# Attention values step: heads packed in pairs into 32-row PSUM blocks, with a new V layout, half-size copy and two transposes instead of four

A Trainium2 kernel in raw Bass, reviewed for correctness before it was run.

## The reference

~~~python
import numpy as np
import jax
import jax.numpy as jnp
def _softmax(x, axis=-1):
    return jax.nn.softmax(x, axis=axis)
def _gelu(x):
    return jax.nn.gelu(x, approximate=True)
def _silu(x):
    return jax.nn.silu(x)
def _sigmoid(x):
    return jax.nn.sigmoid(x)
def _layernorm(x, axis=-1, eps=1e-05):
    m = jnp.mean(x, axis=axis, keepdims=True)
    v = jnp.var(x, axis=axis, keepdims=True)
    return (x - m) / jnp.sqrt(v + eps)
def _scatter_add(tgt, idx, src, axis=0):
    return tgt.at[idx].add(src)
def _segment_sum(src, seg, n):
    return jax.ops.segment_sum(src, seg, n)
kernel_name = 'mk_decoder_preln_d1_seqx_r8_5a46d4'
def setup_inputs(seed: int=0):
    np.random.seed(seed)
    _w = jnp.asarray
    def _rec_inputs():
        import jax
        import jax.numpy as jnp
        _rk = jax.random.key(seed)
        x = 0.0002417 + 0.9998 * jax.random.normal(jax.random.fold_in(_rk, 1), (32, 128, 128), jnp.float32)
        _lenS = 128 - jax.random.randint(jax.random.fold_in(_rk, 7), (32,), 0, max(1, 128 // 4) + 1, jnp.int32)
        _lenS2 = 128 - jax.random.randint(jax.random.fold_in(_rk, 8), (32,), 0, max(1, 128 // 4) + 1, jnp.int32)
        _ctx_1024P = jax.random.normal(jax.random.fold_in(_rk, 11), (32, 16, 128), jnp.float32)
        _ctx_1024c = jax.random.dirichlet(jax.random.fold_in(_rk, 511), 0.3 * jnp.ones((16,), jnp.float32), (32, 128))
        _ctx_1024t = jnp.einsum('bsk,bkd->bsd', _ctx_1024c, _ctx_1024P)
        _ctx_1024t = _ctx_1024t * jax.lax.rsqrt(jnp.mean(jnp.square(_ctx_1024t)) + 1e-12) * 0.953939
        ctx_1024 = 7.22013e-05 + 1.00017 * (_ctx_1024t + 0.3 * jax.random.normal(jax.random.fold_in(_rk, 611), (32, 128, 128), jnp.float32))
        return (x, ctx_1024)
    x, ctx_1024 = _rec_inputs()
    def _L0_attn_setup():
        import jax, jax.numpy as jnp
        import numpy as np
        import math
        B, T, C = (2, 256, 128)
        NH = 16
        HD = C // NH
        def _rope_factor(T, d, dtype):
            theta = 1.0 / 10000.0 ** (2.0 * jnp.arange(0, d // 2, dtype=jnp.float32) / d)
            seq = jnp.arange(1, T + 1, dtype=jnp.float32)
            ang = jnp.einsum('n,d->nd', seq, theta)
            ang = jnp.concatenate([ang, ang], axis=-1)
            return (jnp.cos(ang) + jnp.sin(ang)).astype(dtype)
        key = jax.random.key(seed)
        ks = jax.random.split(key, 5)
        s = 0.02
        return {'x': jax.random.normal(ks[0], (B, T, C), dtype=jnp.float32), 'W_attn': jax.random.normal(ks[1], (3 * C, C), dtype=jnp.float32) * s, 'b_attn': jax.random.normal(ks[2], (3 * C,), dtype=jnp.float32) * s, 'W_proj': jax.random.normal(ks[3], (C, C), dtype=jnp.float32) * s, 'b_proj': jax.random.normal(ks[4], (C,), dtype=jnp.float32) * s}
    _L0_attn_all = _L0_attn_setup()
    _L0_attn_in = {k: v for k, v in _L0_attn_all.items() if k in ('W_attn', 'b_attn', 'W_proj', 'b_proj')}
    del _L0_attn_all
    def _L0_xattn_setup():
        import jax, jax.numpy as jnp
        import numpy as np
        D_MODEL = 128
        B, S = (4, 256)
        key = jax.random.key(seed)
        ks = jax.random.split(key, 10)
        s = 1.0 / np.sqrt(D_MODEL)
        return {'k': jax.random.normal(ks[0], (B, S, D_MODEL), jnp.float32), 'v': jax.random.normal(ks[1], (B, S, D_MODEL), jnp.float32), 'q': jax.random.normal(ks[2], (B, S, D_MODEL), jnp.float32), 'Wk': jax.random.normal(ks[3], (D_MODEL, D_MODEL), jnp.float32) * s, 'Wv': jax.random.normal(ks[4], (D_MODEL, D_MODEL), jnp.float32) * s, 'bv': jnp.zeros((D_MODEL,), jnp.float32), 'Wq': jax.random.normal(ks[5], (D_MODEL, D_MODEL), jnp.float32) * s, 'bq': jnp.zeros((D_MODEL,), jnp.float32), 'Wo': jax.random.normal(ks[6], (D_MODEL, D_MODEL), jnp.float32) * s, 'bo': jnp.zeros((D_MODEL,), jnp.float32)}
    _L0_xattn_all = _L0_xattn_setup()
    _L0_xattn_in = {k: v for k, v in _L0_xattn_all.items() if k in ('Wk', 'Wv', 'bv', 'Wq', 'bq', 'Wo', 'bo')}
    del _L0_xattn_all
    def _L0_ffn_setup():
        import jax, jax.numpy as jnp
        import numpy as np
        B, S, D, F, E, K = (4, 256, 128, 256, 8, 2)
        key = jax.random.key(seed)
        ks = jax.random.split(key, 9)
        sc = 0.02
        return {'hidden_states': jax.random.normal(ks[0], (B, S, D), jnp.float32), 'router_w': jax.random.normal(ks[1], (E, D), jnp.float32) * sc, 'w_gate': jax.random.normal(ks[2], (E, D, F), jnp.float32) * sc, 'w_up': jax.random.normal(ks[3], (E, D, F), jnp.float32) * sc, 'w_down': jax.random.normal(ks[4], (E, F, D), jnp.float32) * sc, 'sw_gate': jax.random.normal(ks[5], (D, F), jnp.float32) * sc, 'sw_up': jax.random.normal(ks[6], (D, F), jnp.float32) * sc, 'sw_down': jax.random.normal(ks[7], (F, D), jnp.float32) * sc, 'gate_w': jax.random.normal(ks[8], (1, D), jnp.float32) * sc}
    _L0_ffn_all = _L0_ffn_setup()
    _L0_ffn_in = {k: v for k, v in _L0_ffn_all.items() if k in ('router_w', 'w_gate', 'w_up', 'w_down', 'sw_gate', 'sw_up', 'sw_down', 'gate_w')}
    del _L0_ffn_all
    return {'x': x, 'ctx_1024': ctx_1024, 'L0_attn_W_attn': _L0_attn_in['W_attn'], 'L0_attn_b_attn': _L0_attn_in['b_attn'], 'L0_attn_W_proj': _L0_attn_in['W_proj'], 'L0_attn_b_proj': _L0_attn_in['b_proj'], 'L0_xattn_Wk': _L0_xattn_in['Wk'], 'L0_xattn_Wv': _L0_xattn_in['Wv'], 'L0_xattn_bv': _L0_xattn_in['bv'], 'L0_xattn_Wq': _L0_xattn_in['Wq'], 'L0_xattn_bq': _L0_xattn_in['bq'], 'L0_xattn_Wo': _L0_xattn_in['Wo'], 'L0_xattn_bo': _L0_xattn_in['bo'], 'L0_ffn_router_w': _L0_ffn_in['router_w'], 'L0_ffn_w_gate': _L0_ffn_in['w_gate'], 'L0_ffn_w_up': _L0_ffn_in['w_up'], 'L0_ffn_w_down': _L0_ffn_in['w_down'], 'L0_ffn_sw_gate': _L0_ffn_in['sw_gate'], 'L0_ffn_sw_up': _L0_ffn_in['sw_up'], 'L0_ffn_sw_down': _L0_ffn_in['sw_down'], 'L0_ffn_gate_w': _L0_ffn_in['gate_w']}
def reference(x, ctx_1024, L0_attn_W_attn, L0_attn_b_attn, L0_attn_W_proj, L0_attn_b_proj, L0_xattn_Wk, L0_xattn_Wv, L0_xattn_bv, L0_xattn_Wq, L0_xattn_bq, L0_xattn_Wo, L0_xattn_bo, L0_ffn_router_w, L0_ffn_w_gate, L0_ffn_w_up, L0_ffn_w_down, L0_ffn_sw_gate, L0_ffn_sw_up, L0_ffn_sw_down, L0_ffn_gate_w):
    import jax
    import jax.numpy as jnp
    def _L0_attn_ref(x, W_attn, b_attn, W_proj, b_proj):
        import jax, jax.numpy as jnp
        import numpy as np
        import math
        B, T, C = (2, 256, 128)
        NH = 16
        HD = C // NH
        def _rope_factor(T, d, dtype):
            theta = 1.0 / 10000.0 ** (2.0 * jnp.arange(0, d // 2, dtype=jnp.float32) / d)
            seq = jnp.arange(1, T + 1, dtype=jnp.float32)
            ang = jnp.einsum('n,d->nd', seq, theta)
            ang = jnp.concatenate([ang, ang], axis=-1)
            return (jnp.cos(ang) + jnp.sin(ang)).astype(dtype)
        Bs, Ts, Cs = x.shape
        qkv = x @ W_attn.T + b_attn
        q, k, v = jnp.split(qkv, 3, axis=-1)
        def to_heads(t):
            return t.reshape(Bs, Ts, NH, HD).transpose(0, 2, 1, 3)
        q, k, v = (to_heads(q), to_heads(k), to_heads(v))
        f = _rope_factor(Ts, HD, x.dtype)
        q = q * f
        k = k * f
        att = jnp.einsum('bhqd,bhkd->bhqk', q, k) * (1.0 / math.sqrt(HD))
        causal = jnp.tril(jnp.ones((Ts, Ts), dtype=bool))
        att = jnp.where(causal, att, jnp.finfo(att.dtype).min)
        att = jax.nn.softmax(att, axis=-1)
        y = jnp.einsum('bhqk,bhkd->bhqd', att, v)
        y = y.transpose(0, 2, 1, 3).reshape(Bs, Ts, Cs)
        y = y @ W_proj.T + b_proj
        return y
    def _L0_xattn_ref(k, v, q, Wk, Wv, bv, Wq, bq, Wo, bo):
        import jax, jax.numpy as jnp
        import numpy as np
        D_MODEL = 128
        B, S = (4, 256)
        kp = jnp.einsum('bsd,ed->bse', k, Wk)
        vp = jnp.einsum('bsd,ed->bse', v, Wv) + bv
        qp = jnp.einsum('bsd,ed->bse', q, Wq) + bq
        scale = 1.0 / jnp.sqrt(jnp.float32(kp.shape[-1]))
        scores = jnp.einsum('bqd,bkd->bqk', qp, kp) * scale
        probs = jax.nn.softmax(scores, axis=-1)
        ctx = jnp.einsum('bqk,bkd->bqd', probs, vp)
        return jnp.einsum('bqd,ed->bqe', ctx, Wo) + bo
    def _L0_ffn_ref(hidden_states, router_w, w_gate, w_up, w_down, sw_gate, sw_up, sw_down, gate_w):
        import jax, jax.numpy as jnp
        import numpy as np
        B, S, D, F, E, K = (4, 256, 128, 256, 8, 2)
        bsz, seq_len, d = hidden_states.shape
        x = hidden_states.reshape(-1, d)
        T = x.shape[0]
        n_exp = router_w.shape[0]
        logits = x @ router_w.T
        probs = jax.nn.softmax(logits, axis=-1)
        rw, sel = jax.lax.top_k(probs, K)
        cw = jnp.zeros((T, n_exp), x.dtype).at[jnp.arange(T)[:, None], sel].set(rw)
        g = jnp.einsum('td,edf->etf', x, w_gate)
        u = jnp.einsum('td,edf->etf', x, w_up)
        h = jax.nn.silu(g) * u
        y = jnp.einsum('etf,efd->etd', h, w_down)
        moe_out = jnp.einsum('te,etd->td', cw, y)
        shared = jax.nn.silu(x @ sw_gate) * (x @ sw_up) @ sw_down
        gate = jax.nn.sigmoid(x @ gate_w.T)
        out = moe_out + gate * shared
        return out.reshape(bsz, seq_len, d)
    x = x + _L0_attn_ref(_layernorm(x, axis=-1), L0_attn_W_attn, L0_attn_b_attn, L0_attn_W_proj, L0_attn_b_proj)
    x = x + _L0_xattn_ref(ctx_1024, ctx_1024, _layernorm(x, axis=-1), L0_xattn_Wk, L0_xattn_Wv, L0_xattn_bv, L0_xattn_Wq, L0_xattn_bq, L0_xattn_Wo, L0_xattn_bo)
    x = x + _L0_ffn_ref(_layernorm(x, axis=-1), L0_ffn_router_w, L0_ffn_w_gate, L0_ffn_w_up, L0_ffn_w_down, L0_ffn_sw_gate, L0_ffn_sw_up, L0_ffn_sw_down, L0_ffn_gate_w)
    return x
_drawn_inputs = setup_inputs
def setup_inputs(seed=0):
    import zlib
    import numpy as np
    out = dict(_drawn_inputs(seed))
    spreads = {'L0_xattn_bv': (0.0, 0.1), 'L0_xattn_bq': (0.0, 0.338), 'L0_xattn_bo': (0.0, 0.1)}
    factors = {'L0_attn_W_attn': 5.984,
     'L0_attn_b_attn': 8.0,
     'L0_attn_W_proj': 5.41,
     'L0_attn_b_proj': 3.11,
     'L0_ffn_router_w': 8.0,
     'L0_ffn_w_gate': 8.0,
     'L0_ffn_w_up': 8.0,
     'L0_ffn_w_down': 8.0,
     'L0_ffn_sw_gate': 8.0,
     'L0_ffn_sw_up': 8.0,
     'L0_ffn_sw_down': 8.0,
     'L0_ffn_gate_w': 8.0}
    for name, (base, spread) in spreads.items():
        noise = np.random.default_rng([zlib.crc32(name.encode()), seed]).standard_normal(out[name].shape)
        drawn = base * np.exp(spread * noise) if base else spread * noise
        out[name] = jnp.asarray(drawn.astype(out[name].dtype))
    for name, factor in factors.items():
        out[name] = (out[name] * factor).astype(out[name].dtype)
    return out
~~~

## The kernel before

This version passed the check below.

Parts that the change does not touch are left out, as marked.

~~~python
from contextlib import ExitStack
import concourse.bass as bass
from concourse import mybir
fp32 = mybir.dt.float32
fp32r = mybir.dt.float32r
bf16 = mybir.dt.bfloat16
u32 = mybir.dt.uint32
ALU = mybir.AluOpType
ACT = mybir.ActivationFunctionType
AX = mybir.AxisListType
B = 32
T = 128
C = 128
NH = 16
HD = C // NH
GB = 4
NG = B // GB
HJ = 4
NJ = NH // HJ
HR = 3 * HD
KR = HJ * HR
VW = 32
E = 8
FF = 256
NE = E + 1
FT = FF // 128
EPS = 1e-5
QSCALE = HD ** -0.5
XSCALE = C ** -0.5
MASKED = -3.0e38
HIDDEN = -1.0e30
REG = B * T + T
TILES = 2 * B + E - 1
SPARE = E - 1
XROWS = E * REG + SPARE * T
TRASH = 2 * B * T
RW = 132
RK = 33
AHEAD = 3
XL = 12
ORDER = {
# ... lines 42 to 123 left out
LATE = {"weights": NJ, "split": 2, "gate_up": 1}
GROUP_STAGES = ("norm_x_stats", "rstd_x", "norm_x", "turn_x", "project", "route", "ranks")
ENTRIES = [entry for entries in ORDER.values() for entry in entries]
FIRST_SLOT = -max(ahead for _, ahead, _, _ in ENTRIES)
END_SLOT = B - min(ahead for name, ahead, _, _ in ENTRIES if name not in LATE)
# ... lines 129 to 134 left out
SCORE_BANKS = 4
SLOT = [(0, 0, 512), (1, 0, 512), (2, 0, 512), (3, 0, 512)]
ROUTE_CONSTS = 4 + 2 * E + 4
CONSTS = 15
FIRST_CONSTS = 4
STORES = 2
W_LOADS = 15
BANK = {"turn_xprobs": 2, "turn_x": 3, "turn_y": 2, "xproject": 0, "attn_out": 3, "values": 3, "xscores": 1, "turn_ffn": 3, "xout": 2, "turn_max": 2, "project_v": 2, "tall_sums": 1, "router": 0, "turn_x2": 0, "ranks": 3, "project": (3, 1)}
# ... lines 143 to 152 left out
FILL, FILLS = bank_fills()
# ... lines 154 to 156 left out
BURSTS, BURST = bursts()
def score_bank(item, j):
    return (NJ * BURST[item] + j) % SCORE_BANKS
def build(nc, x, ctx_in, W_attn, b_attn, W_proj, b_proj, Wk, Wv, bv, Wq, bq, Wo, bo, router_w,
          w_gate, w_up, w_down, sw_gate, sw_up, sw_down, gate_w, rope, lo_sign, out):
    ctx = ExitStack()
    with ctx:
        def sb(name, shape, dt=fp32):
            return ctx.enter_context(nc.sbuf_tensor(name, shape, dt))
        def sem(name):
            return ctx.enter_context(nc.semaphore(name))
        res = sb("res", [T, B, C])
        x3T = sb("x3T", [C, B * T])
        xn1 = sb("xn1", [T, GB, C])
        xT = sb("xT", [C, 2, GB * T])
        qk = sb("qk", [128, 2, 2, GB * T])
        max_row = sb("max_row", [128, 2, HJ * T], fp32r)
        one_row4 = sb("one_row4", [128, T], fp32r)
        xe = sb("xe", [128, 2, 4, T], fp32r)
        wide = sb("wide", [128, 2 * E * 2 * FF], fp32r)
        k_heads = wide[:, 0:2 * HJ * GB * T].bitcast(fp32).rearrange("p (g i t) -> p g i t", g=2, i=HJ)
        q_heads = wide[:, 2 * HJ * GB * T:].bitcast(fp32).rearrange("p (g i t) -> p g i t", g=2, i=HJ)
        wgu_hi = wide[:, 0:E * 2 * FF].rearrange("p (e f) -> p e f", e=E)
        wgu_lo = wide[:, E * 2 * FF:].rearrange("p (e f) -> p e f", e=E)
        s_copy = sb("s_copy", [T, 2, HJ * T])
        negmax = sb("negmax", [T, 2, NH])
        max_rows = sb("max_rows", [NH, T], fp32r)
        probs = sb("probs", [T, 2, NH, T])
        vst = sb("vst", [T, GB, NH, VW])
        x1 = sb("x1", [T, 4, C])
        x1b = sb("x1b", [T, 4, C])
        yu = sb("yu", [T, NJ * T])
        xT_hi = sb("xT_hi", [C, 2, GB * T], fp32r)
        xT_lo = sb("xT_lo", [C, 2, GB * T], fp32r)
        ysum = sb("ysum", [T, NH])
        yn = sb("yn", [T, C])
        ynT = sb("ynT", [C, T])
        xn2 = sb("xn2", [T, C])
        ctx_t = sb("ctx_t", [T, 4, C])
        xcT = sb("xcT", [C, 2, 2, T])
        qa = sb("qa", [C, T])
        cm = sb("cm", [T, 2, C])
        xneg = sb("xneg", [T, 1])
        xsum = sb("xsum", [T, 2, 1])
        xinv = sb("xinv", [T, 1])
        xprobs = sb("xprobs", [T, T])
        xprobsT = sb("xprobsT", [T, T])
        xrow = sb("xrow", [T, 2, 2, GB, RW])
        xrow_i = xrow[:].bitcast(u32)
        st1 = sb("st1", [T, GB, 6]); mv1 = sb("mv1", [T, GB, 2]); ln1 = sb("ln1", [T, GB]); rs1 = sb("rs1", [T, GB])
# ... lines 207 to 220 left out
        posu = sb("posu", [T, 2, 2, GB], u32)
        wgs_hi = sb("wgs_hi", [128, 2 * FF], fp32r)
        wgs_lo = sb("wgs_lo", [128, 2 * FF], fp32r)
        tri16 = sb("tri16", [128, 128], bf16)
        ones16 = sb("ones16", [128, 128], bf16)
# ... lines 226 to 230 left out
        padpos = sb("padpos", [T, E], u32)
        ident = sb("ident", [128, 128])
        ident16 = sb("ident16", [128, 128], bf16)
        causal = sb("causal", [T, 2, 4, T], bf16)
# ... lines 235 to 240 left out
        brow = sb("brow", [1, 2, C])
        rope4 = sb("rope4", [HD // 2, 2, T])
        rope_rows = sb("rope_rows", [HD // 2, 128])
        one_row = sb("one_row", [1, 128])
        wqk = sb("wqk", [C, 2, C])
# ... lines 246 to 248 left out
        wM = sb("wM", [C, C])
        bqA = sb("bqA", [C, 1])
        bias1 = sb("bias1", [T, C])
        bias2 = sb("bias2", [T, C])
        wd = sb("wd", [128, NE, FT, C])
        flat = probs[:].rearrange("p r h t -> p (r h t)")
        raw = flat[:, 0:12 * C].rearrange("p (k c) -> p k c", c=C)
        wa = raw[:, 0:3, :]
        wsq = raw[:, 3:8, :]
        bcol = raw[:, 8:10, :]
        h_all = flat[:, 0:2 * FT * 512].rearrange("p (r f t) -> p r f t", r=2, f=FT)
        silu = flat[:, 2 * FT * 512:3 * FT * 512].rearrange("p (f t) -> p f t", f=FT)
        kcol = sb("kcol", [T, 1])
        ids = sb("ids", [T, 1], u32)
        ramps = sb("ramps", [T, 32], u32)
        wgs_raw = flat[:, 3072:3072 + 2 * FF]
        ramp32 = sb("ramp32", [T, 32])
        ypair = x3T[:].rearrange("p (b c) -> p b c", b=B)
        wgu_raw = [m[:, 0:4 * 2 * FF].rearrange("p (e f) -> p e f", e=4) for m in (vst[:].rearrange("p u h v -> p (u h v)"), flat)]
        xload = sb("xload", [T, XL, RW])
        xload_i = xload[:].bitcast(u32)
        padrow = sb("padrow", [T, E + SPARE, RW])
        padrow_i = padrow[:].bitcast(u32)
        xe_hi = xe[:, 0]
        xe_lo = xe[:, 1]
        yload = wide[:, 0:B * 2 * C].bitcast(fp32).rearrange("p (b r) -> p b r", b=B)
        vflat = vst[:].rearrange("p u h v -> p (u h v)")
        xsilu = vflat[:, 0:768].rearrange("p (n f) -> p n f", n=3)
        xh = vflat[:, 768:1536].rearrange("p (n f) -> p n f", n=3)
        xhT = flat[:, 3 * FT * 512:3 * FT * 512 + 768].rearrange("p (n f) -> p n f", n=3)
        ybuf = ctx_t
        cmp32 = vflat[:, 1536:1536 + E * 32].rearrange("p (e k) -> p e k", e=E)
        xs = nc.dram_tensor("xs", (XROWS, RW), fp32).ap()
        ys = nc.dram_tensor("ys", (TRASH + (E + SPARE) * T, C), fp32).ap()
        SC = [ctx.enter_context(nc.psum_tensor(f"ps_scores{i}", [T, 512], fp32)) for i in range(SCORE_BANKS)]
        PS, PT = SC[0:2], SC[2:4]
        PM = [ctx.enter_context(nc.psum_tensor(f"ps_shared{i}", [T, 512], fp32)) for i in range(8 - SCORE_BANKS)] + SC[4:]
        x_in = [sem("x_in0"), sem("x_in1")]
        w_in = sem("w_in"); wd_in = sem("wd_in"); wgu_in = [sem("wgu_in0"), sem("wgu_in1")]
        ctx_loaded = [sem(f"ctx_loaded{i}") for i in range(4)]
        out_written = sem("out_written")
        filled = [sem(f"bank_filled{i}") for i in range(len(SLOT))]
        drained = [sem(f"bank_drained{i}") for i in range(len(SLOT))]
        set_filled = [sem(f"set_filled{i}") for i in range(4)]; set_drained = [sem(f"set_drained{i}") for i in range(4)]
        const_ready = sem("const_ready"); arranged = sem("arranged"); pool_step = sem("pool_step"); setup_done = sem("setup_done")
# ... lines 294 to 365 left out
        def _(sp):
# ... lines 367 to 374 left out
            sp.dma_start(rows[:, 2:4, :], b_attn[0:2 * C].rearrange("(a k n) -> a k n", a=1, k=2)).then_inc(w_in, 16)
            sp.dma_start(rope4[:], rope[0:HD // 2]).then_inc(w_in, 16)
            sp.dma_start(res[:, GB:B, :], x[GB:B].rearrange("b t c -> t b c")).then_inc(x_in[1], 16)
            for u in range(4):
# ... lines 379 to 382 left out
            for k, m in enumerate((sw_gate, sw_up)):
                sp.dma_start(wgs_raw[:, k * FF:(k + 1) * FF], m).then_inc(wgs_in, 16)
            def turn_x2(b):
                if b + 4 >= B:
# ... lines 387 to 390 left out
            def project(g, n):
# ... lines 392 to 396 left out
                for i in range(HJ):
                    sp.dma_start(heads[i:128:HJ, g % 2, i, :], qk[i:128:HJ, g % 2, 1 - n, :]).then_inc(placed[g % 2], 16)
            def turn_max(b):
                w.bank_read(("turn_max", b))
# ... lines 401 to 405 left out
            for e in range(E):
                for k, m in enumerate((w_gate[e], w_up[e])):
                    sp.dma_start(wgu_raw[e // 4][:, e % 4, k * FF:(k + 1) * FF], m).then_inc(wgu_in[e // 4], 16)
            sp.wait_ge(pad_ready, 2)
            for j in range(SPARE):
# ... lines 411 to 438 left out
        def _(pool):
# ... lines 440 to 445 left out
            def norm_x_rows(g):
# ... lines 447 to 451 left out
                pool.tensor_tensor(xn1[:], xn1[:], rs1[:].rearrange("p (u a) -> p u a", a=1).broadcast_to([T, GB, C]), ALU.mult)\
                    .then_inc(x_normed, 1)
            def const(ins):
                consts[0] += 1
                ins.then_inc(const_ready, 1)
                pool.wait_ge(const_ready, consts[0])
            consts = [0]
            def diagonal(m):
                const(pool.memset(m[:], 0.0))
                const(pool.affine_select(out=m[:], in_=m[:], compare_op=ALU.not_equal, fill=1.0, base=0,
                                         pattern=[[-1, 128]], channel_multiplier=1))
            diagonal(ident)
            const(pool.memset(eps[:], EPS))
            const(pool.memset(one_row[:], 1.0))
            assert consts[0] == FIRST_CONSTS
            diagonal(ident16)
            const(pool.memset(causal[:], 0.0))
            for j in range(4):
                r = slice(32 * j, 32 * (j + 1))
                const(pool.affine_select(out=causal[r, 0], in_=causal[r, 0], compare_op=ALU.is_ge, fill=MASKED, base=0,
                                         pattern=[[32, 4], [-1, T]], channel_multiplier=1))
                const(pool.affine_select(out=causal[r, 1], in_=causal[r, 1], compare_op=ALU.is_ge, fill=HIDDEN, base=0,
                                         pattern=[[-32, 4], [1, T]], channel_multiplier=-1))
            assert consts[0] == CONSTS
            norm_x_rows(0)
            const(pool.memset(vst[:], 0.0))
            const(pool.memset(vst[:, :, :, HD:HD + 1], 1.0))
            assert consts[0] == CONSTS + STORES
            pool.memset(one_row4[:].bitcast(fp32), 1.0).then_inc(ones_set, 1)
            pool.wait_ge(ones_set, 1)
            const(pool.memset(tri16[:], 1.0))
            const(pool.affine_select(out=tri16[:], in_=tri16[:], compare_op=ALU.is_gt, fill=0.0, base=0,
                                     pattern=[[1, 128]], channel_multiplier=-1))
            const(pool.memset(ones16[:], 1.0))
            const(pool.memset(xrow[:, :, :, :, C + 2:RW], 0.0))
            for e in range(E):
                const(pool.memset(eoff[:, e:e + 1], float(e * REG)))
                const(pool.memset(iota8[:, e:e + 1], float(e)))
            const(pool.memset(cum[:, 0, 0, :], 0.0))
            const(pool.iota(rowid[:], pattern=[[1, 2], [2 * T, GB]], base=0, channel_multiplier=2))
            const(pool.iota(ids[:], pattern=[[0, 1]], base=0, channel_multiplier=1))
            pool.iota(ramps[:], pattern=[[128, 32]], base=0, channel_multiplier=0).then_inc(const_ready, 1)
            def norm_x(g):
                if g > 0:
                    norm_x_rows(g)
# ... lines 497 to 528 left out
        def _(pe):
# ... lines 530 to 532 left out
            for k in range(3):
                pe.transpose(PM[0][:, k * C:(k + 1) * C], wa[:, k, :], ident[:])
            pe.transpose(PM[0][:, 3 * C:4 * C], wsq[:, 0, :], ident[:]).then_inc(set_filled[0], 1)
            pe.transpose(PM[1][:, 0:C], wsq[:, 4, :], ident[:])
            pe.transpose(PM[1][:, C:C + NE], wr[:], ident[0:NE, 0:NE])
            pe.wait_ge(arranged, 2)
            for k in range(2):
                mm = pe.matmul(PM[1][:, 2 * C + k:2 * C + k + 1], brow[:, k, :], one_row[:, 0:1], start=True, stop=True)
            mm.then_inc(set_filled[1], 1)
            pe.matmul(PM[2][:, 0:C], wsq[:, 3, :], wsq[:, 1, :], start=True, stop=True)
            pe.matmul(PM[2][:, C:C + 1], wsq[:, 1, :], cols[:, 2:3], start=True, stop=True)
            pe.matmul(PM[2][:, 2 * C:4 * C], rope_rows[:], rope4[:].rearrange("p k t -> p (k t)"), start=True, stop=True).then_inc(set_filled[2], 1)
            pe.wait_ge(set_drained[0], 1)
            pe.wait_ge(set_drained[1], 1)
# ... lines 547 to 550 left out
            pe.matmul(PM[3][:, 2 * C:3 * C], bcol[:, 1, :], woT[:], start=True, stop=False)
            pe.matmul(PM[3][:, 2 * C:3 * C], one_row[:], rows[:, 1, :], start=False, stop=True).then_inc(set_filled[3], 1)
            def turn_x(g):
                bank = w.bank_free(("turn_x", g))
                w.ge(x_normed, g + 1)
                for u in range(GB):
                    mm = pe.transpose(bank[:, u * T:(u + 1) * T], xn1[:, u, :], ident[:])
                mm.then_inc(put_bank(("turn_x", g)), 1)
            def project(g, n):
                bank = w.bank_free(("project", g, n))
                w.bank_read(("turn_x", g))
                if g == 0 and n == 0:
                    pe.wait_ge(setup_done, 1)
                pe.matmul(bank[:], wqk[:, 1 - n, :], xT[:, g % 2, :], start=True, stop=True).then_inc(put_bank(("project", g, n)), 1)
            def project_v(b):
                bank = w.bank_free(("project_v", b))
# ... lines 567 to 571 left out
            def scores(b):
                g, ts = b // GB, slice(b % GB * T, (b % GB + 1) * T)
                bank = w.scores_free(("scores", b))
                pe.wait_ge(k_placed[g % 2], 16 * HJ * (g // 2 + 1))
                w.bank_read(("project", g, 1))
                for j in range(NJ):
# ... lines 578 to 581 left out
                for j in range(NJ):
                    r = slice(32 * j, 32 * (j + 1))
                    for a in range(4):
                        keys = T - 32 * a
                        mm = pe.matmul(bank[j][32 * a:32 * (a + 1), :].rearrange("p (i t) -> p i t", i=HJ)[:, :, 32 * a:], ident16[r, r],
                                       causal[r, 0, a, 32 * a:].rearrange("p (i t) -> p i t", i=1).broadcast_to([32, HJ, keys]),
                                       start=False, stop=True, skip_group_check=True)
                    mm.then_inc(scored, 1)
            def turn_max(b):
                bank = w.bank_free(("turn_max", b))
                w.ge(maxed, NJ * (b + 1))
                pe.transpose(bank[0:NH, 0:T], negmax[:, b % 2, :], ident[:]).then_inc(put_bank(("turn_max", b)), 1)
            def scores_t(b):
                g, ts = b // GB, slice(b % GB * T, (b % GB + 1) * T)
# ... lines 596 to 599 left out
                for j in range(NJ):
                    pe.matmul(bank[j][:], one_row4[32 * j:32 * j + 1, :], max_row[32 * j:32 * j + 1, b % 2, :], start=True, stop=False)
                pe.wait_ge(q_placed[g % 2], 16 * HJ * (g // 2 + 1))
                for j in range(NJ):
                    r = slice(32 * j, 32 * (j + 1))
                    pe.matmul(bank[j][:], qk[r, g % 2, 1, ts], q_heads[r, g % 2, :, ts], start=False, stop=True)
                for j in range(NJ):
                    r = slice(32 * j, 32 * (j + 1))
                    for a in range(4):
                        last = 32 * (a + 1)
                        mm = pe.matmul(bank[j][32 * a:last, :].rearrange("p (i t) -> p i t", i=HJ)[:, :, 0:last], ident16[r, r],
                                       causal[r, 1, a, 0:last].rearrange("p (i t) -> p i t", i=1).broadcast_to([32, HJ, last]),
                                       start=False, stop=True, skip_group_check=True)
                    mm.then_inc(scored_t, 1)
            def values(b):
                bank = w.bank_free(("values", b))
                w.ge(exped, NJ * (b + 1))
                w.bank_read(("project_v", b))
                for j in range(NJ):
                    for i in range(HJ):
                        h = j * HJ + i
                        mm = pe.matmul(bank[VW * i:VW * (i + 1), j * T:(j + 1) * T], vst[:, b % 4, h, :],
                                       probs[:, b % 2, h, :], start=True, stop=True, skip_group_check=True)
                mm.then_inc(put_bank(("values", b)), 1)
            def tall_sums(b):
                bank = w.bank_free(("tall_sums", b))
                w.bank_read(("values", b))
                for j in range(NJ):
                    mm = pe.transpose(bank[:, j * T:(j + 1) * T], yu[:, j * T:(j + 1) * T], ident[:])
                mm.then_inc(put_bank(("tall_sums", b)), 1)
            def turn_y(b):
                bank = w.bank_free(("turn_y", b))
                w.bank_read(("tall_sums", b))
                pe.transpose(bank[:, 0:T], yn[:], ident[:]).then_inc(put_bank(("turn_y", b)), 1)
            def attn_out(b):
                bank = w.bank_free(("attn_out", b))
                w.bank_read(("turn_y", b))
                pe.matmul(bank[:, 0:C], ynT[:], wpT[:], start=True, stop=True).then_inc(put_bank(("attn_out", b)), 1)
            def turn_x2(b):
                bank = w.bank_free(("turn_x2", b))
                w.ge(xn2_ready, b + 1)
                pe.wait_ge(ctx_loaded[b % 4], 16 * (b // 4 + 1))
                pe.transpose(bank[:, 0:T], xn2[:], ident[:])
                pe.transpose(bank[:, T:2 * T], ctx_t[:, b % 4, :], ident[:])\
                    .then_inc(put_bank(("turn_x2", b)), 1)
            def xproject(b):
                bank = w.bank_free(("xproject", b))
                w.bank_read(("turn_x2", b))
                pe.matmul(bank[:, 0:T], wA[:], xcT[:, b % 2, 0, :], start=True, stop=True)
                pe.matmul(bank[:, T:2 * T], xcT[:, b % 2, 1, :], wM[:], start=True, stop=True)\
                    .then_inc(put_bank(("xproject", b)), 1)
            def xscores(b):
                bank = w.bank_free(("xscores", b))
                w.bank_read(("xproject", b))
                pe.matmul(bank[:, 0:T], qa[:], xcT[:, b % 2, 1, :], start=True, stop=True)\
                    .then_inc(put_bank(("xscores", b)), 1)
            def turn_xprobs(b):
                bank = w.bank_free(("turn_xprobs", b))
                w.bank_read(("xscores", b))
                pe.transpose(bank[:, 0:T], xprobs[:], ident[:]).then_inc(put_bank(("turn_xprobs", b)), 1)
            def xout(b):
                bank = w.bank_free(("xout", b))
# ... lines 662 to 664 left out
            def turn_ffn(b):
                bank = w.bank_free(("turn_ffn", b))
                w.ge(xn3_ready, b + 1)
                pe.transpose(bank[:, 0:T], xrow[:, (b // GB) % 2, 0, b % GB, 0:C], ident[:]).then_inc(put_bank(("turn_ffn", b)), 1)
            def router(b):
                bank = w.bank_free(("router", b))
                w.bank_read(("turn_ffn", b))
                pe.matmul(bank[:, 0:NE], x3T[:, b * T:(b + 1) * T], wrT[:], start=True, stop=True).then_inc(put_bank(("router", b)), 1)
            def ranks(g):
                bank = w.bank_free(("ranks", g))
# ... lines 675 to 677 left out
                pe.matmul(bank[:, 0:GB * E], ones16[:], cum[:, g % 2].rearrange("p u e -> p (u e)"), start=False, stop=True)
                pe.matmul(bank[:, GB * E:GB * E + E], ones16[:], nxt, start=True, stop=True).then_inc(put_bank(("ranks", g)), 1)
            def gate_up(g):
                k = g % 2
# ... lines 682 to 690 left out
                for f in range(FT):
                    w.ge(h_ready, FT * (g - 1) + f + 1)
                    for dst, col, done in ((PS[f], f * 128, gate_done), (PT[f], FF + f * 128, up_done)):
                        for r, (a, m) in enumerate(((wgs_hi, xT_hi), (wgs_hi, xT_lo), (wgs_lo, xT_hi))):
                            mm = pe.matmul(dst[:], a[:, col:col + 128], m[:, k, :], start=(r == 0), stop=(r == 2))
                        mm.then_inc(done, 1)
            def down(g):
                pe.wait_ge(h_ready, FT * (g + 1))
# ... lines 699 to 705 left out
                for f in range(FT):
                    for t in range(GB):
                        mm = pe.matmul(PM[g % 2][:, t * C:(t + 1) * C], h_all[:, g % 2, f, t * T:(t + 1) * T],
                                       wd[:, E, f, :], start=(f == 0 and t == 0), stop=(f == FT - 1 and t == GB - 1),
                                       skip_group_check=True)
                mm.then_inc(down_done, 1)
            w.run("PE", dict(turn_x=turn_x, project=project, project_v=project_v, scores=scores, turn_max=turn_max, scores_t=scores_t,
                       values=values, tall_sums=tall_sums, turn_y=turn_y, attn_out=attn_out, turn_x2=turn_x2,
# ... lines 714 to 719 left out
            for k in range(2):
                mm = pe.matmul(PM[2][0:1, k * 128:(k + 1) * 128], tab[:, 2 + k, 0:1], ident[:], start=True, stop=True)
            mm.then_inc(tabled, 1)
            down(AHEAD - 1)
            def turn(i):
                pe.wait_ge(xloaded[i % XL], 16 * (i // XL + 1))
                w.ge(xe_split, i - 1)
                if i < 2:
                    pe.wait_ge(h_ready, FT * AHEAD)
                pe.transpose(PT[i % 2][:, 0:T], xload[:, i % XL, 0:C], ident[:]).then_inc(xe_turned, 1)
            def gates(i, e):
                w.ge(xe_split, i + 1)
# ... lines 732 to 734 left out
                for r, (a, m) in enumerate(((xe_hi, wgu_hi), (xe_hi, wgu_lo), (xe_lo, wgu_hi))):
                    mm = pe.matmul(PS[i % 2][:], a[:, i % 4, :], m[:, bass.ds(e, 1), :].rearrange("p a f -> p (a f)"),
                                   start=(r == 0), stop=(r == 2))
                mm.then_inc(xe_gated, 1)
            def turn_h(i):
                w.ge(xe_h, i + 1)
                w.ge(xe_hT, i - 1)
                for f in range(FT):
                    mm = pe.transpose(PM[2 + i % 2][:, f * 128:(f + 1) * 128], xh[:, i % 3, f * 128:(f + 1) * 128], ident[:])
                mm.then_inc(xe_h_turned, 1)
            def downs(i, e):
                w.ge(xe_hT, i + 1)
# ... lines 747 to 749 left out
                for f in range(FT):
                    mm = pe.matmul(PM[i % 2][:, 0:C], xhT[:, i % 3, f * 128:(f + 1) * 128],
                                   wd[:, bass.ds(e, 1), f, :].rearrange("p a c -> p (a c)"), start=(f == 0), stop=(f == FT - 1))
                mm.then_inc(xe_downed, 1)
            pe.wait_ge(table_ready, 1)
            expert = {}
# ... lines 756 to 779 left out
        def _(act):
# ... lines 781 to 786 left out
            def turn_max(b):
                bank, drain = w.bank_filled(("turn_max", b))
                w.ge(max_placed, 16 * b)
                act.activation(max_rows[:], bank[0:NH, 0:T], ACT.Copy).then_inc(drain, 1)
            def rstd_x(g):
                w.ge(x_stats, g + 1)
                if g == 0:
                    act.wait_ge(const_ready, FIRST_CONSTS)
                act.activation(ln1[:], mv1[:, :, 1], ACT.Ln, bias=eps[:, 0:1]).then_inc(x_ln, 1)
                w.ge(x_ln, g + 1)
                act.activation(rs1[:], ln1[:], ACT.Exp, scale=-0.5).then_inc(x_rstd, 1)
            def turn_x(g):
                bank, drain = w.bank_filled(("turn_x", g))
                for u in range(GB):
                    w.bank_read(("project_v", GB * (g - 2) + u))
                act.activation(xT[:, g % 2, :], bank[:], ACT.Copy).then_inc(drain, 1)
            def project_v(b):
                bank, drain = w.bank_filled(("project_v", b))
                if b < GB:
                    act.wait_ge(const_ready, CONSTS + STORES)
                act.activation(vst[:, b % 4, :, 0:HD], bank[:, 0:C].rearrange("p (h d) -> p h d", d=HD), ACT.Copy)\
                    .then_inc(drain, 1)
            def copy(b, j):
                w.ge(scored, NJ * b + j + 1)
                w.ge(maxed, NJ * (b - 1) + j + 1)
                act.activation(s_copy[:, j - 2, :], SC[score_bank(("scores", b), j)][:], ACT.Copy).then_inc(copied, 1)
            def exps(b, j):
                w.ge(scored_t, NJ * b + j + 1)
                act.activation(probs[:, b % 2, j * HJ:(j + 1) * HJ, :].rearrange("p a t -> p (a t)"),
                               SC[score_bank(("scores_t", b), j)][:], ACT.Exp)\
                    .then_inc(exped, 1)
            def values(b):
                bank, drain = w.bank_filled(("values", b))
                w.bank_read(("tall_sums", b - 1))
                act.activation(yu[:], bank[:], ACT.Copy).then_inc(drain, 1)
            def turn_y(b):
                bank, drain = w.bank_filled(("turn_y", b))
                w.bank_read(("attn_out", b - 1))
                act.activation(ynT[:], bank[:, 0:T], ACT.Copy).then_inc(drain, 1)
            def rstd_xattn(b):
                w.ge(x1_stats, b + 1)
                act.activation(ln2[:], mv2[:, 1:2], ACT.Ln, bias=eps[:, 0:1]).then_inc(x1_ln, 1)
                w.ge(x1_ln, b + 1)
                act.activation(rs2[:], ln2[:], ACT.Exp, scale=-0.5).then_inc(x1_rstd, 1)
            def turn_x2(b):
                bank, drain = w.bank_filled(("turn_x2", b))
                act.activation(xcT[:, b % 2].rearrange("p a t -> p (a t)"), bank[:, 0:2 * T], ACT.Copy).then_inc(drain, 1)
            def xproject(b):
                bank, drain = w.bank_filled(("xproject", b))
                w.bank_read(("xout", b - 2))
                act.activation(qa[:], bank[:, 0:T], ACT.Identity, bias=bqA[:, 0:1])
                act.activation(cm[:, b % 2, :], bank[:, T:2 * T], ACT.Copy).then_inc(drain, 1)
            def xscores(b):
                bank, drain = w.bank_filled(("xscores", b))
# ... lines 841 to 844 left out
            def turn_xprobs(b):
                bank, drain = w.bank_filled(("turn_xprobs", b))
                w.bank_read(("xout", b - 1))
                act.activation(xprobsT[:], bank[:, 0:T], ACT.Copy).then_inc(drain, 1)
            def rstd_ffn(b):
                w.ge(x2_stats, b + 1)
# ... lines 851 to 853 left out
            def turn_ffn(b):
                bank, drain = w.bank_filled(("turn_ffn", b))
                act.activation(x3T[:, b * T:(b + 1) * T], bank[:, 0:T], ACT.Copy).then_inc(drain, 1)
            def route(g):
                act.wait_ge(centred, g + 1)
                act.activation(mx9[:], mx9[:], ACT.Exp).then_inc(route_exped, 1)
            def split(g):
                w.ge(up_done, FT * (g - 1))
                act.activation(xT_hi[:, g % 2, :], x3T[:, g * GB * T:(g + 1) * GB * T], ACT.Copy).then_inc(xb_hi_done, 1)
            def silus(g):
                for f in range(FT):
# ... lines 865 to 867 left out
            def weights(n):
                for e in (2 * n, 2 * n + 1):
                    act.wait_ge(wgu_in[e // 4], 16 * 2 * 4)
                    act.wait_ge(scored_t, NJ * B)
                    act.activation(wgu_hi[:, e, :], wgu_raw[e // 4][:, e % 4, :], ACT.Copy).then_inc(wgu_hi_done, 1)
            w.run("ACT", dict(turn_max=turn_max, copy=copy, rstd_x=rstd_x, turn_x=turn_x, project_v=project_v, exps=exps,
                       values=values, turn_y=turn_y, rstd_xattn=rstd_xattn, turn_x2=turn_x2,
# ... lines 875 to 880 left out
            def round_x(i):
                act.wait_ge(xe_turned, i + 1)
                w.ge(xe_gated, i - 3)
                act.activation(xe_hi[:, i % 4, :], PT[i % 2][:, 0:T], ACT.Copy).then_inc(xe_hi_done, 1)
            def gated(i):
                act.wait_ge(xe_gated, i + 1)
                w.ge(xe_h, i - 2)
                act.activation(xsilu[:, i % 3, :], PS[i % 2][:, 0:FF], ACT.Silu).then_inc(xe_silu, 1)
            def keep_y(i):
                act.wait_ge(xe_downed, i + 1)
                w.ge(y_written[i % 4], 16 * (i // 4))
                act.activation(ybuf[:, i % 4, :], PM[i % 2][:, 0:C], ACT.Copy).then_inc(xe_y, 1)
            for s in range(TILES + 4):
                if s < TILES:
# ... lines 895 to 904 left out
        def _(dve):
# ... lines 906 to 929 left out
            dve.tensor_copy(brow[:].rearrange("a k (r d i) -> a k r d i", r=NJ, i=HJ),
                            rows[:, 2:4, :].rearrange("a k (r i d) -> a k r d i", r=NJ, i=HJ)).then_inc(arranged, 1)
            dve.wait_ge(const_ready, FIRST_CONSTS)
            dve.tensor_copy(rope_rows[:].rearrange("p (n d i) -> p n d i", n=2 * NJ, i=HJ),
                            ident[0:HD // 2, 0:HD // 2].rearrange("p (n d i) -> p n d i", n=1, i=1)
                            .broadcast_to([HD // 2, 2 * NJ, HD // 2, HJ])).then_inc(arranged, 1)
            clear(k_heads[:, 0])
            dve.wait_ge(set_filled[1], 1)
# ... lines 938 to 975 left out
                if g == 0:
                    clear(q_heads[:, 0])
                    clear(k_heads[:, 1])
                    clear(q_heads[:, 1])
                    late_setup()
            def row_max(b, j):
                if j < 2:
                    w.ge(scored, NJ * b + j + 1)
                    part = SC[score_bank(("scores", b), j)][:]
                else:
                    w.ge(copied, 2 * b + j - 1)
                    part = s_copy[:, j - 2, :]
                if j == 0:
                    w.bank_read(("turn_max", b - 2))
                dve.reduce_max(negmax[:, b % 2, j * HJ:(j + 1) * HJ], part.rearrange("p (i t) -> p i t", i=HJ),
                               axis=AX.X, negate=True).then_inc(maxed, 1)
            def tall_sums(b):
                bank, drain = w.bank_filled(("tall_sums", b))
                heads = bank[:].rearrange("p (h v) -> p h v", v=VW)
                dve.reciprocal(ysum[:].rearrange("p (h a) -> p h a", a=1), heads[:, :, HD:HD + 1]).then_inc(y_inverse, 1)
                w.ge(y_inverse, b + 1)
                w.bank_read(("turn_y", b - 1))
                dve.tensor_tensor(yn[:].rearrange("p (h d) -> p h d", d=HD), heads[:, :, 0:HD],
                                  ysum[:].rearrange("p (h a) -> p h a", a=1).broadcast_to([T, NH, HD]), ALU.mult)\
                    .then_inc(drain, 1)
            def one(b):
                return res[:, b, :]
            def attn_out(b):
                bank, drain = w.bank_filled(("attn_out", b))
                w.ge(xbias_added, b // GB + 1)
                w.ge(x1b_ready, b - 3)
                w.ge(xn2_ready, b - 3)
                dve.tensor_tensor(x1[:, b % 4, :], bank[:, 0:C], one(b), ALU.add).then_inc(drain, 1)
                w.bank_read(("attn_out", b))
                dve.bn_stats(st2[:], x1[:, b % 4, :]).then_inc(x1_part, 1)
                w.ge(x1_part, b + 1)
                w.ge(xn2_ready, b)
# ... lines 1013 to 1024 left out
            def xscores(b):
                bank, _ = w.bank_filled(("xscores", b))
                w.bank_read(("xscores", b - 1))
                dve.reduce_max(xneg[:], bank[:, 0:T], axis=AX.X, negate=True).then_inc(xneg_ready, 1)
            def turn_xprobs(b):
                w.bank_read(("xscores", b))
# ... lines 1031 to 1159 left out
            def hidden_x(i):
                dve.wait_ge(xe_silu, i + 1)
                w.ge(xe_h_turned, i - 2)
                dve.scalar_tensor_tensor(out=xh[:, i % 3, :], in0=xsilu[:, i % 3, :], scalar=xload[:, i % XL, C:C + 1],
                                         in1=PS[i % 2][:, FF:2 * FF], op0=ALU.mult, op1=ALU.mult).then_inc(xe_h, 1)
            def keep_hT(i):
                dve.wait_ge(xe_h_turned, i + 1)
                w.ge(xe_downed, i - 2)
                dve.tensor_copy(xhT[:, i % 3, :], PM[2 + i % 2][:, 0:FF]).then_inc(xe_hT, 1)
            for s in range(TILES + 3):
                if s < TILES:
# ... lines 1171 to 1191 left out
NAMES = ['x', 'ctx_1024', 'L0_attn_W_attn', 'L0_attn_b_attn', 'L0_attn_W_proj', 'L0_attn_b_proj', 'L0_xattn_Wk',
# ... lines 1193 to 1206 left out
def kernel(**inputs):
# ... lines 1208 to 1212 left out
    for name, a in [(n, np.ascontiguousarray(inputs[n])) for n in NAMES] \
            + [("rotary", rotary_factors()), ("lo_signs", lo_signs())]:
        arrays[f"in_{name}"] = a
        args.append(nc.dram_tensor(f"in_{name}", a.shape, mybir.dt.from_np(a.dtype), kind="ExternalInput").ap())
    args.append(nc.dram_tensor("out_x", (B, T, C), fp32, kind="ExternalOutput").ap())
# ... lines 1218 to 1220 left out
~~~

## The change

Each head needs only nine of the 32 rows that its value product occupied, so two heads now share one 32-row block. V is stored per pair as three 16-column parts: even head, zeros, odd head. A 32-column window at offset 0 or 16 puts each head in its own half of the block, and the two products of a pair are summed in PSUM. The values bank then fills 256 columns instead of 512, which halves the ScalarE copy into `yu` and the PE transposes.

~~~diff
--- before.py
+++ after.py
@@ -19,8 +19,10 @@
 NJ = NH // HJ
 HR = 3 * HD
 KR = HJ * HR
 VW = 32
+VH = VW // 2
+VP = 3 * VH
 E = 8
 FF = 256
 NE = E + 1
 FT = FF // 128
@@ -181,12 +183,14 @@
         s_copy = sb("s_copy", [T, 2, HJ * T])
         negmax = sb("negmax", [T, 2, NH])
         max_rows = sb("max_rows", [NH, T], fp32r)
         probs = sb("probs", [T, 2, NH, T])
-        vst = sb("vst", [T, GB, NH, VW])
+        vst = sb("vst", [T, GB * NH * VW])
+        v_pairs = vst[:, 0:GB * NH // 2 * VP].rearrange("p (u a v) -> p u a v", u=GB, v=VP)
+        v_parts = vst[:, 0:GB * NH // 2 * VP].rearrange("p (a r s) -> p a r s", r=3, s=VH)
         x1 = sb("x1", [T, 4, C])
         x1b = sb("x1b", [T, 4, C])
-        yu = sb("yu", [T, NJ * T])
+        yu = sb("yu", [T, 2 * T])
         xT_hi = sb("xT_hi", [C, 2, GB * T], fp32r)
         xT_lo = sb("xT_lo", [C, 2, GB * T], fp32r)
         ysum = sb("ysum", [T, NH])
         yn = sb("yn", [T, C])
@@ -263,17 +267,17 @@
         ramps = sb("ramps", [T, 32], u32)
         wgs_raw = flat[:, 3072:3072 + 2 * FF]
         ramp32 = sb("ramp32", [T, 32])
         ypair = x3T[:].rearrange("p (b c) -> p b c", b=B)
-        wgu_raw = [m[:, 0:4 * 2 * FF].rearrange("p (e f) -> p e f", e=4) for m in (vst[:].rearrange("p u h v -> p (u h v)"), flat)]
+        wgu_raw = [m[:, 0:4 * 2 * FF].rearrange("p (e f) -> p e f", e=4) for m in (vst[:], flat)]
         xload = sb("xload", [T, XL, RW])
         xload_i = xload[:].bitcast(u32)
         padrow = sb("padrow", [T, E + SPARE, RW])
         padrow_i = padrow[:].bitcast(u32)
         xe_hi = xe[:, 0]
         xe_lo = xe[:, 1]
         yload = wide[:, 0:B * 2 * C].bitcast(fp32).rearrange("p (b r) -> p b r", b=B)
-        vflat = vst[:].rearrange("p u h v -> p (u h v)")
+        vflat = vst[:]
         xsilu = vflat[:, 0:768].rearrange("p (n f) -> p n f", n=3)
         xh = vflat[:, 768:1536].rearrange("p (n f) -> p n f", n=3)
         xhT = flat[:, 3 * FT * 512:3 * FT * 512 + 768].rearrange("p (n f) -> p n f", n=3)
         ybuf = ctx_t
@@ -474,9 +478,9 @@
                                          pattern=[[-32, 4], [1, T]], channel_multiplier=-1))
             assert consts[0] == CONSTS
             norm_x_rows(0)
             const(pool.memset(vst[:], 0.0))
-            const(pool.memset(vst[:, :, :, HD:HD + 1], 1.0))
+            const(pool.memset(v_parts[:, :, 0:3:2, HD:HD + 1], 1.0))
             assert consts[0] == CONSTS + STORES
             pool.memset(one_row4[:].bitcast(fp32), 1.0).then_inc(ones_set, 1)
             pool.wait_ge(ones_set, 1)
             const(pool.memset(tri16[:], 1.0))
@@ -614,19 +618,21 @@
             def values(b):
                 bank = w.bank_free(("values", b))
                 w.ge(exped, NJ * (b + 1))
                 w.bank_read(("project_v", b))
-                for j in range(NJ):
-                    for i in range(HJ):
-                        h = j * HJ + i
-                        mm = pe.matmul(bank[VW * i:VW * (i + 1), j * T:(j + 1) * T], vst[:, b % 4, h, :],
-                                       probs[:, b % 2, h, :], start=True, stop=True, skip_group_check=True)
+                for r in range(2):
+                    for half in range(2):
+                        for i in range(4):
+                            pair = half * 4 + i
+                            mm = pe.matmul(bank[VW * i:VW * (i + 1), half * T:(half + 1) * T],
+                                           v_pairs[:, b % 4, pair, r * VH:r * VH + VW], probs[:, b % 2, 2 * pair + r, :],
+                                           start=(r == 0), stop=(r == 1), skip_group_check=True)
                 mm.then_inc(put_bank(("values", b)), 1)
             def tall_sums(b):
                 bank = w.bank_free(("tall_sums", b))
                 w.bank_read(("values", b))
-                for j in range(NJ):
-                    mm = pe.transpose(bank[:, j * T:(j + 1) * T], yu[:, j * T:(j + 1) * T], ident[:])
+                for half in range(2):
+                    mm = pe.transpose(bank[:, half * T:(half + 1) * T], yu[:, half * T:(half + 1) * T], ident[:])
                 mm.then_inc(put_bank(("tall_sums", b)), 1)
             def turn_y(b):
                 bank = w.bank_free(("turn_y", b))
                 w.bank_read(("tall_sums", b))
@@ -803,9 +809,10 @@
             def project_v(b):
                 bank, drain = w.bank_filled(("project_v", b))
                 if b < GB:
                     act.wait_ge(const_ready, CONSTS + STORES)
-                act.activation(vst[:, b % 4, :, 0:HD], bank[:, 0:C].rearrange("p (h d) -> p h d", d=HD), ACT.Copy)\
+                act.activation(v_parts[:, b % 4 * NH // 2:(b % 4 + 1) * NH // 2, 0:3:2, 0:HD],
+                               bank[:, 0:C].rearrange("p (a r d) -> p a r d", r=2, d=HD), ACT.Copy)\
                     .then_inc(drain, 1)
             def copy(b, j):
                 w.ge(scored, NJ * b + j + 1)
                 w.ge(maxed, NJ * (b - 1) + j + 1)
@@ -817,9 +824,9 @@
                     .then_inc(exped, 1)
             def values(b):
                 bank, drain = w.bank_filled(("values", b))
                 w.bank_read(("tall_sums", b - 1))
-                act.activation(yu[:], bank[:], ACT.Copy).then_inc(drain, 1)
+                act.activation(yu[:], bank[:, 0:2 * T], ACT.Copy).then_inc(drain, 1)
             def turn_y(b):
                 bank, drain = w.bank_filled(("turn_y", b))
                 w.bank_read(("attn_out", b - 1))
                 act.activation(ynT[:], bank[:, 0:T], ACT.Copy).then_inc(drain, 1)
@@ -990,9 +997,9 @@
                 dve.reduce_max(negmax[:, b % 2, j * HJ:(j + 1) * HJ], part.rearrange("p (i t) -> p i t", i=HJ),
                                axis=AX.X, negate=True).then_inc(maxed, 1)
             def tall_sums(b):
                 bank, drain = w.bank_filled(("tall_sums", b))
-                heads = bank[:].rearrange("p (h v) -> p h v", v=VW)
+                heads = bank[:, 0:2 * T].rearrange("p (h v) -> p h v", v=VH)
                 dve.reciprocal(ysum[:].rearrange("p (h a) -> p h a", a=1), heads[:, :, HD:HD + 1]).then_inc(y_inverse, 1)
                 w.ge(y_inverse, b + 1)
                 w.bank_read(("turn_y", b - 1))
                 dve.tensor_tensor(yn[:].rearrange("p (h d) -> p h d", d=HD), heads[:, :, 0:HD],
~~~

## The check

The check is the build for the chip, then a run in the instruction-level simulator with its race detector on. The run must end, and the outputs must be finite and agree with the reference within bounds. The ways it can end:

A. it passes
B. a data race: two accesses to the same memory (SBUF, PSUM or DRAM) that nothing orders, a PSUM bank conflict among them
C. a semaphore race: a wait that different increments can meet, or an increment or clear that is not ordered with a wait and can change what the wait sees
D. deadlock or hang: instructions wait on each other for ever, whether the build finds the cycle, the simulator stops, or the run times out
E. NaN or inf turns up in an output or on the way
F. wrong values: finite, but they differ from the reference by more than the check allows
G. a read of memory that was never written or still holds another tile's data, or an access out of bounds
H. the build refuses the kernel: no space, an operand or instruction that the hardware rules do not allow, or a check of the builder such as low-precision accumulation
I. the chip stops the program with an error

## The review, before the run

**PSUM accumulation in `values` (least trusted).** Previously every matmul was a whole group, `start=True, stop=True`, so the written-bits never mattered. Now each pair is a two-matmul group, `start=(r == 0), stop=(r == 1)`, and `r` is the outermost loop.

For quadrant i = 0 the issue order is:
1. r=0, half=0, start: writes columns 0:128 and sets their bits.
2. r=0, half=1, start: writes columns 128:256.
3. r=1, half=0, no start: columns 0:128.
4. r=1, half=1, no start: columns 128:256.

All four target partitions 0:32 of one 2 KiB bank. The Trainium skill (PSUM — Partial Sum Buffer) says that a starting matmul clears the bits of the whole bank on the quadrants it writes, and that a matmul without start overwrites where the bit is clear. Step 2 therefore clears the bits step 1 set. Step 3 overwrites instead of adding. Step 4 adds correctly.

`down` shows that this model is in force here. It uses `start=(f == 0 and t == 0)` and relies on that one start having cleared the columns of t = 1..3. It passed before.

In step 3 the stationary window is `r * VH:r * VH + VW` = 16:48, the zero part followed by the odd head. The even head's 16 rows become 0 · probs = 0, its denominator row included. This hits heads 0, 2, 4 and 6 of every batch item; quadrants 1 to 3 behave like quadrant 0.

**Consequence.** `yu` copies the zeros and the transposes carry them on. `dve.reciprocal(... heads[:, :, HD:HD + 1])` takes 1/0 = inf, and the multiply by `heads[:, :, 0:HD]` gives 0 · inf = NaN in `yn`. `attn_out` contracts over all channels, so NaN fills the residual. `skip_group_check=True` suppresses a builder complaint about interleaved groups. No race is involved, since all of these matmuls are on PE in program order.

**Layout of V.** `GB * NH // 2 * VP` = 32·48 = 1536, which fits in 2048. `v_pairs` is 4×8×48 and `v_parts` is 32×3×16. `0:3:2` picks parts 0 and 2; stepped slices with a ragged end already work in `heads[i:128:HJ, ...]`. The ScalarE write covers pairs 8(b%4) to 8(b%4)+8, shape [8, 2, 8], matching the bank view. Safe.

**Initialisation.** `pool.memset(vst[:], 0.0)` covers the middle parts, then the ones columns are set. `const` still makes two increments, so `CONSTS + STORES` holds. ScalarE waits for that before writing, and PE's wait on `project_v` follows. Safe.

**Head order.** Row 32i + 16r + s of half h lands at transposed column 128h + 32i + 16r + s = 16(8h + 2i + r) + s. That is head 2·pair + r, matching `v=VH`. Safe.

**Coverage and reads.** Four i values write all 128 partitions and two halves write columns 0:256. The copy and the VectorE view read only `0:2 * T`, and both transposes write all of that. No unwritten read.

**Semaphores.** `values` and `tall_sums` still increment once, on the last matmul or transpose. `values` ends with r=1, half=1, i=3, after all the others. Counts and the `bank_read` waits are unchanged.

**Reuse.** `wgu_raw`, `xsilu`, `xh` and `cmp32` keep the same byte ranges in the flat `vst`. The order of `values(b)` before the later `project_v(b + 4)` is untouched. Safe.

**Operand rules.** Output partitions start at 0/32/64/96 with 32 columns of weights; contraction is over 128 rows. Fine.

Putting `r` innermost would not make two starts in one bank a problem: each pair would finish before the next start cleared its bits. As written, nothing closes this suspicion.

Chances: A 4%, B 2%, C 1%, D 1%, E 83%, F 6%, G 1%, H 2%, I 0%.

Forecast: E

## The result

The version produced NaN or inf.

~~~text
NonfiniteError: ysum has 4096 nonfinite elements, 25%
~~~

## The repair

A later version passed the same check. Against the failing version:

~~~diff
--- before.py
+++ after.py
@@ -619,19 +619,19 @@
                 bank = w.bank_free(("values", b))
                 w.ge(exped, NJ * (b + 1))
                 w.bank_read(("project_v", b))
                 for r in range(2):
                     for half in range(2):
                         for i in range(4):
                             pair = half * 4 + i
                             mm = pe.matmul(bank[VW * i:VW * (i + 1), half * T:(half + 1) * T],
                                            v_pairs[:, b % 4, pair, r * VH:r * VH + VW], probs[:, b % 2, 2 * pair + r, :],
-                                           start=(r == 0), stop=(r == 1), skip_group_check=True)
+                                           start=(r == 0 and half == 0), stop=(r == 1 and half == 1), skip_group_check=True)
                 mm.then_inc(put_bank(("values", b)), 1)
             def tall_sums(b):
                 bank = w.bank_free(("tall_sums", b))
                 w.bank_read(("values", b))
                 for half in range(2):
                     mm = pe.transpose(bank[:, half * T:(half + 1) * T], yu[:, half * T:(half + 1) * T], ident[:])
                 mm.then_inc(put_bank(("tall_sums", b)), 1)
             def turn_y(b):
                 bank = w.bank_free(("turn_y", b))
~~~

## Why

The fault is in PE's `values`, in the flags `start=(r == 0), stop=(r == 1)` together with the loop order `r`, `half`, `i`. Two accumulation groups are open at once in the same bank and the same 32 partitions, and both begin with a start.

Take i = 0, whose outputs all lie in partitions 0:32 of one bank:

1. r=0, half=0, start: the product for pair 0 is written to columns 0:128 and their bits are set.
2. r=0, half=1, start: the bits of the whole bank on these 32 partitions are cleared, then columns 128:256 are written and set. The data in columns 0:128 stays, but its bits are now clear.
3. r=1, half=0, no start: the bits of columns 0:128 are clear, so the product overwrites them.
4. r=1, half=1, no start: the bits of columns 128:256 are set, so the product is added, as intended.

The rule behind steps 2 to 4 is the Trainium skill's page PSUM — Partial Sum Buffer: a start clears bits over the whole 2 KiB bank on the quadrants written, and leaves the data alone.

In step 3 the weights are `v_pairs[:, b % 4, pair, r * VH:r * VH + VW]`, columns 16:48 of the pair. Their first 16 columns are the zero part, so rows 0:16 of the block become exact zeros. Those rows held the even head's product, including the row made by its column of ones, the softmax denominator. The same happens for i = 1 to 3.

Pairs 0 to 3 of half 0 therefore lose their even heads, which are heads 0, 2, 4 and 6. The zeros pass through `yu` and the transposes. `dve.reciprocal(ysum...` then takes 1/0 in those four columns, and `ysum` is where the tool reports.

The share fits: 4 heads of 16 is 25%. If half 1 had also lost its even heads, it would have been 50%. The absolute count is less clear. `ysum` is declared `[T, NH]`, 2048 elements, while 4096 at 25% implies 16384, eight times that. Nothing shown says how the tool counts, for instance whether it adds up several writes.

The repair is one line. With `start=(r == 0 and half == 0)`, each quadrant gets one start, from the first matmul issued there. That start clears the bits of the other half's columns too. The r=0, half=1 matmul then finds clear bits and overwrites whatever an earlier use of the bank left. Both r=1 matmuls find set bits and add.

This cures the fault, since the even heads are kept; it does not merely silence the check. `down` already used the same idiom with `start=(f == 0 and t == 0)`.

The other half of the line, `stop=(r == 1 and half == 1)`, marks one end per quadrant to match. By the same page the end flag has no observable effect on hardware. Whether the simulator needs that edit was not run separately.

Making `r` the innermost loop with the original flags should also work, because each pair would be complete before the next start in its quadrant. Not run.

## On a chip

Yes, the partial sums of heads 0, 2, 4 and 6 would be lost on a chip as well. The Trainium skill's PSUM — Partial Sum Buffer records exactly this as measured on trn2: a second start in the same bank and quadrant makes the first group's next matmul overwrite, and no error is raised. That the zero denominators then give nonfinite values is shown here only by the simulator run.

## The review in hindsight

The review found the fault and the letter. The deciding step was to list the four matmuls of one quadrant in issue order and apply the bank-wide clear: "Step 2 therefore clears the bits step 1 set. Step 3 overwrites instead of adding."

Checking what step 3 overwrites with is what separated E from F. The window 16:48 begins with the zero part, so the denominators become exactly zero rather than merely wrong. Its list of heads 0, 2, 4 and 6 agrees with the reported 25%.

It also tested its model of the bits against `down`, which had passed with a single start covering several column ranges. The repair uses that same form.

The printed text does not support the sentence that `skip_group_check=True` "suppresses a builder complaint about interleaved groups". Nothing shown says what that option checks, and the forecast did not depend on it.

## What to carry to other kernels

When single-matmul groups become accumulating ones, list the matmuls per bank and 32-partition quadrant in issue order, and look for a second start before the first group has ended. Disjoint columns do not protect a group, because a start clears the written-bits of the whole bank on that quadrant. Either give the start only to the first matmul issued in each bank and quadrant at each use of the bank, as the repair does for groups in disjoint columns, or finish one group before opening the next. Then work out what the overwriting product holds: here it was exact zeros in a denominator, so the loss showed as nonfinite values.
